# A change to a kernel

A Trainium2 kernel in raw Bass. Each change is traced through the code before it is run; then its result is given, and at the end why.

## The inputs

From the reference program:

~~~python
kernel_name = 'mk_vit_tower_d1_tok_img256_r4_b56edf'
~~~

The reference program's inputs, by name, type and shape:

~~~text
x: float32 [8, 64, 128, 64]
L0_tok_W: float32 [64, 1152]
L0_attn_w_qkv: float32 [64, 1536]
L0_attn_w_out: float32 [512, 64]
L0_attn_b_out: float32 [64]
L0_ffn_router_w1: float32 [64, 32]
L0_ffn_router_b1: float32 [32]
L0_ffn_router_w2: float32 [32, 6]
L0_ffn_router_b2: float32 [6]
L0_ffn_expert_w1: float32 [6, 64, 64]
L0_ffn_expert_b1: float32 [6, 64]
L0_ffn_expert_w2: float32 [6, 64, 64]
L0_ffn_expert_b2: float32 [6, 64]
L0_ffn_expert_w3: float32 [6, 64, 64]
L0_ffn_expert_b3: float32 [6, 64]
~~~

## The kernel

This version passes the check below. Parts that the changes do not touch are left out, as marked.

~~~python
from contextlib import ExitStack
import numpy as np
import concourse.bass as bass
from concourse import mybir
F32 = mybir.dt.float32
F32R = mybir.dt.float32r
ALU = mybir.AluOpType
ACT = mybir.ActivationFunctionType
AX = mybir.AxisListType
B, C, T, V = 8, 64, 128, 64
PATCH, STRIDE = 16, 8
NP = (T + STRIDE - PATCH) // STRIDE + 1
FREQ = PATCH // 2 + 1
D = 64
TOK = V * NP
P = 128
NT = TOK // P
CH = 512
NK = CH // P
H = 8
E = 6
PAIRS = E // 2
UNITS = PAIRS * 2
RH = 32
EPS = 1e-5
CG = 4
FOLD_K = CG * 2 * FREQ
WROWS = 32
FOLD_PARTS = (("fold", PATCH * CG), ("wfold", C // CG * D))
FIRST_PARTS = (("ident", P), ("wkv", 2 * H * D))
HEADS_PARTS = (("wqT", 4 * D), ("wo", 4 * D))
REST_PARTS = (("w1", E * D), ("w2", PAIRS * P), ("w3", PAIRS * D), ("rw1", P), ("b_out", D),
              ("b1", PAIRS), ("b2", PAIRS), ("rb1", 1), ("rw2", E), ("rb2", E),
              ("b3", D), ("sel", PAIRS * P), ("lower", E * E), ("halves", 2))
def width(parts):
    return sum(w for _, w in parts)
# ... lines 37 to 43 left out
    def __init__(self, register, scale, offset):
        self.register, self.scale, self.offset = register, scale, offset
    def __add__(self, n):
        return Count(self.register, self.scale, self.offset + n)
    def __sub__(self, n):
        return self + -n
    def __mul__(self, n):
        return Count(self.register, self.scale * n, self.offset * n)
    __rmul__ = __mul__
def value(n):
    return n.register * n.scale + n.offset if isinstance(n, Count) else n
def drain(i):
    return not isinstance(i, Count) and i >= B - 1
def last_step(i):
    return not isinstance(i, Count) and i == B
# ... lines 59 to 82 left out
def build(nc, x, fold_in, first_in, heads_in, rest_in, out):
    with ExitStack() as ctx:
        def sb(name, shape, dt=F32):
            return ctx.enter_context(nc.sbuf_tensor(name, shape, dt))
        def sem(name):
            return ctx.enter_context(nc.semaphore(name))
        bank = [ctx.enter_context(nc.psum_tensor(f"bank{n}", [P, CH], F32)) for n in range(8)]
# ... lines 90 to 96 left out
        def z2_ps(u, i):
            return bank[0] if drain(i) and u % 2 else bank[5]
# ... lines 99 to 102 left out
        def outturn_ps(i):
            return bank[3] if last_step(i) else bank[2] if drain(i) else bank[6]
# ... lines 105 to 175 left out
        before = sb("before", [P, NT, E, E])
        outrank = sb("outrank", [P, NT, E, E])
        wsplit = sb("wsplit", [P, NT, WROWS], F32R)
# ... lines 179 to 184 left out
        lnst = {s: {n: sb(f"ln{s}_{n}", [P, NT] + ([6] if n == "stats" else []))
                    for n in ("stats", "diff", "m2", "diff2", "var", "std", "rstd", "mean")}
                for s in "ab"}
        centred = sb("centred", [P, NT, D])
        zeros = sb("zeros", [P, P])
        taps_dram = nc.dram_tensor("taps_dram", [PATCH, C, D], F32, kind="Internal").ap()
# ... lines 191 to 204 left out
        hT_ready = sem("hT_ready")
# ... lines 206 to 208 left out
        lna = sem("lna")
        lna_std = sem("lna_std")
# ... lines 211 to 228 left out
        lnb = sem("lnb")
        lnb_std = sem("lnb_std")
# ... lines 231 to 235 left out
        route = sem("route")
        route_exp = sem("route_exp")
        w_turned = sem("w_turned")
# ... lines 239 to 250 left out
        LN_VAR = NT + 5
        LN_NORMED = NT + 9
        LN_STEPS = LN_NORMED + 2
        ROUTE_STEPS = 20
        def wait(eng, s, count):
            if isinstance(count, Count) or count > 0:
                eng.wait_ge(s, value(count))
        def steps(eng, step):
            step(-2, True, False, False, False)
            step(-1, True, True, False, False)
            step(0, True, True, True, False)
            step(1, True, True, True, True)
            with eng.Fori(0, B - 4) as n:
                step(Count(n, 1, 2), True, True, True, True)
            step(B - 2, False, True, True, True)
            step(B - 1, False, False, True, True)
            step(B, False, False, False, True)
# ... lines 268 to 273 left out
        def _(sp):
            def load_x(b):
                xt = patches_of(b)
                b = value(b)
                for j in range(2):
                    src = x[b, :, :, :].rearrange("c (m q) v -> c m (q v)", q=STRIDE)
                    sp.dma_start(xt[64 * j:64 * j + 64, 0:NP].rearrange("c m s v -> c m (s v)"),
                                 src[:, :, 4 * j * V:(4 * j + 4) * V]).then_inc(x_loaded, 16)
                    sp.dma_start(xt[64 * j:64 * j + 64, NP],
                                 x[b, :, T - 1, :].unsqueeze(1).broadcast_to([C, 4, V])
                                 ).then_inc(x_loaded, 16)
            sp.dma_start(fold_all[:, :], fold_in).then_inc(fold_loaded, 16)
            load_x(0)
            sp.wait_ge(taps_copied, 1)
            rows = PATCH * CG
            for n in range(2):
                sp.dma_start(taps_dram.rearrange("t (g n c) o -> n (t g) (c o)", g=CG, n=2)[n],
                             taps_sb[n * rows:(n + 1) * rows, :]).then_inc(taps_stored, 16)
            sp.wait_ge(taps_stored, 32)
            for j in range(2):
                for half in range(2):
                    first = half * STRIDE + 4 * j
                    sp.dma_start(tap[64 * j:64 * j + 64, half],
                                 taps_dram[first:first + 4].rearrange("s c o -> c s o")
                                 ).then_inc(taps_loaded, 16)
            sp.dma_start(heads_all[:, :], heads_in).then_inc(heads_loaded, 16)
            sp.dma_start(rest_all[:, :], rest_in).then_inc(rest_loaded, 16)
            load_x(1)
            def step(i, do_t, do_a, do_b, do_c, more=True):
                if do_t and do_a and more:
                    sp.wait_ge(tok_done, value(i + 3))
                    load_x(i + 3)
                if do_c:
                    sp.wait_ge(out_ready, value(i))
                    for a in range(2):
                        dst = out[value(i - 1)].rearrange("(v c a k) o -> a v c (k o)", c=2, a=2, k=NK)
                        sp.dma_start(dst[a], out_sb[64 * a:64 * a + 64].rearrange(
                            "v c k o -> v c (k o)")).then_inc(out_stored, 16)
            step(-2, True, False, False, False)
            step(-1, True, True, False, False)
            step(0, True, True, True, False)
            step(1, True, True, True, True)
            with sp.Fori(0, B - 5) as n:
                step(Count(n, 1, 2), True, True, True, True)
            step(B - 3, True, True, True, True, more=False)
            step(B - 2, False, True, True, True)
            step(B - 1, False, False, True, True)
            step(B, False, False, False, True)
            sp.wait_ge(out_stored, 2 * 16 * B)
        @block.tensor
        def _(pe):
# ... lines 325 to 338 left out
            def head_products():
# ... lines 340 to 353 left out
                last.then_inc(prep_mul, 1)
            def tokens(b, part):
                if part == 0:
                    pe.wait_ge(x_loaded, value(64 * b + 64))
                for n in (2 * part, 2 * part + 1):
                    half, s = n // 4, n % 4
                    for c in range(2):
                        last = pe.matmul(tok_ps[64 * c:64 * c + 64, :], tap[:, half, s, :],
                                         patches_of(b)[:, 8 * c + half:8 * c + half + 8, s, :],
                                         start=(n == 0), stop=(n == 7))
                if part == 3:
                    last.then_inc(tok_done, 1)
            def scaled_products(b):
                pe.wait_ge(moment_copied, value(b + 1))
                pe.wait_ge(squared, value(2 * NT * b + 2 * NT))
                for h in range(H):
                    last = pe.matmul(u_ps[64 * (h % 2):64 * (h % 2) + 64, (h // 2) * D:(h // 2 + 1) * D],
                                     moment[:, h * D:(h + 1) * D], vo[:, h % 2, h // 2, :],
                                     start=True, stop=True)
                last.then_inc(u_done, 1)
            def gate_matrix(b):
                pe.wait_ge(u_copied, value(b + 1))
                for q in range(4):
                    last = pe.matmul(g_ps[:, 0:D], qkT[:, q].rearrange("p c i -> p (c i)"),
                                     u_sb[:, q, :], start=(q == 0), stop=(q == 3))
                last.then_inc(g_done, 1)
            def attention(b):
                pe.wait_ge(g_split, value(2 * b + 2))
                for n in range(NT):
                    for g in (g_h, g_l):
                        last = pe.matmul(y_ps[:, group(n) * D:(group(n) + 1) * D],
                                         xnT[:, n * P:(n + 1) * P], g[:, :],
                                         start=(g is g_h), stop=(g is g_l))
                last.then_inc(y_done, 1)
            def step(i, do_t, do_a, do_b, do_c):
                t, a, b, c = i + 2, i + 1, i, i - 1
                def turn_h():
                    pe.wait_ge(hT_ready, value(a + 1))
                    wait(pe, squared, 2 * NT * a)
                    for k in range(NK):
                        last = pe.transpose(hturn_ps[:, k * P:(k + 1) * P], hT[:, k * P:(k + 1) * P],
                                            ident_sb[:, :])
                    last.then_inc(h_turned, 1)
                def turn_weights():
                    if not do_b:
                        pe.wait_ge(route, ROUTE_STEPS * B)
                    for k in range(NK):
                        last = pe.transpose(wturn_ps[0:2 * WROWS, k * P:(k + 1) * P],
                                            wsplit[:, 2 * k:2 * k + 2, :].bitcast(F32), ident_sb[:, :])
                    last.then_inc(w_turned, 1)
                def first(u, c=c):
                    pair, ch = u // 2, u % 2
                    if u == 0:
                        wait(pe, hid2_ready, UNITS * c)
                    elif u == 1 and drain(i) and c == b:
                        pe.wait_ge(hidw_ready, UNITS * c)
                    elif u == 1:
                        wait(pe, out_ready, c)
                    elif u == 2:
                        wait(pe, outT_ready, c)
                    else:
                        pe.wait_ge(hid1_ready, value(UNITS * c + u - 2))
                    for w in (w1_h, w1_l):
                        last = pe.matmul(f_ps[u % 3][:, :], w[:, pair * P:(pair + 1) * P],
                                         fT[:, ch * CH:(ch + 1) * CH],
                                         start=(w is w1_h), stop=(w is w1_l))
                    last.then_inc(z1_done, 1)
                def second(u, c=c):
                    if u < 2:
                        pe.wait_ge(hid1_ready, value(UNITS * c + 4))
                    if drain(i):
                        pe.wait_ge(hid2_ready, UNITS * c + max(u - 1, 0))
                    elif u > 0:
                        pe.wait_ge(hid2_ready, value(UNITS * c + u))
                    pe.matmul(z2_ps(u, i)[:, :], w2_sb[:, u // 2, :], hid1[u][:, :],
                              start=True, stop=True).then_inc(z2_done, 1)
                def spread(u):
                    pair, ch = u // 2, u % 2
                    if u == 0:
                        pe.wait_ge(hid1_ready, value(UNITS * c + 5))
                        pe.wait_ge(wT_ready, value(c + 1))
                    elif not last_step(i):
                        pe.wait_ge(hidw_ready, value(UNITS * c + (u - 1 if drain(i) else u)))
                    elif u == 3:
                        pe.wait_ge(out_ready, c)
                    elif u == 4:
                        pe.wait_ge(hid2_ready, UNITS * B)
                    r = slice(WROWS * ch, WROWS * ch + 2 * E)
                    pe.matmul(wb_ps(u, i)[:, :], sel_r[r, pair * P:(pair + 1) * P], wT[r, :],
                              start=True, stop=True).then_inc(wb_done, 1)
                def third(pair):
                    if pair == 0:
                        pe.matmul(z3_ps[:, :], b3_st[:, :], wT[:, :], start=True, stop=False)
                    pe.wait_ge(hidw_ready, value(UNITS * c + 2 * pair + 2))
                    for ch in range(2):
                        pe.matmul(z3_ps[64 * ch:64 * ch + 64, :], w3_sb[:, pair, :],
                                  hidw[(2 * pair + ch) % 4][:, :], start=False,
                                  stop=(pair == PAIRS - 1)).then_inc(z3_done, 1)
                def turn_out():
                    pe.wait_ge(outT_ready, value(c + 1))
                    if drain(i):
                        pe.wait_ge(h2_ready, B)
                    for k in range(NK):
                        last = pe.transpose(outturn_ps(i)[:, k * P:(k + 1) * P], outT[:, k * P:(k + 1) * P],
                                            ident_sb[:, :])
                    last.then_inc(out_turned, 1)
                def turn_f():
                    pe.wait_ge(lnb, value(LN_STEPS * b + LN_STEPS))
                    if do_c:
                        pe.wait_ge(wT_ready, value(c + 1))
                    for ch in range(2):
                        for k in range(NK):
                            last = pe.transpose(fturn_ps[ch][:, k * P:(k + 1) * P],
                                                f_split[:, group(ch * NK + k), :].bitcast(F32),
                                                ident_sb[:, :])
                        last.then_inc(f_turned, 1)
                def router_hidden():
                    pe.wait_ge(fT_ready, value(2 * b + 2))
                    for ch in range(2):
                        for w in (rw1_h, rw1_l):
                            last = pe.matmul(rh_ps[ch][:, :], w[:, :], fT[:, ch * CH:(ch + 1) * CH],
                                             start=(w is rw1_h), stop=(w is rw1_l))
                        last.then_inc(rh_done, 1)
                def logits():
                    pe.wait_ge(rh_ready, value(2 * b + 2))
                    for n in range(NT):
                        last = pe.matmul(logit_ps[:, group(n) * 8:group(n) * 8 + E],
                                         rhid[:, n * P:(n + 1) * P], rw2_sb[:, :], start=True, stop=True)
                    last.then_inc(logits_done, 1)
                def turn_xn():
                    pe.wait_ge(lna, value(LN_STEPS * a + LN_STEPS))
                    if do_b:
                        pe.wait_ge(u_copied, value(b + 1))
                    for ch in range(2):
                        for k in range(NK):
                            last = pe.transpose(xturn_ps[ch][:, k * P:(k + 1) * P],
                                                xn_split[:, group(ch * NK + k), :].bitcast(F32),
                                                ident_sb[:, :])
                        last.then_inc(xn_turned, 1)
                def keys(n):
                    for half in range(2):
                        m = 2 * n + half
                        if m == 0:
                            pe.wait_ge(xnT_ready, value(2 * a + 2))
                        elif m == 2:
                            if do_b:
                                pe.wait_ge(h2_ready, value(b + 1))
                        elif m >= 3:
                            pe.wait_ge(squared, value(2 * NT * a + m - 2))
                        for w in (wkv_h, wkv_l):
                            last = pe.matmul(bank[m % 3][:, :], xnT[:, n * P:(n + 1) * P],
                                             w[:, half * H:(half + 1) * H, :],
                                             start=(w is wkv_h), stop=(w is wkv_l))
                        last.then_inc(kv_done, 1)
                def moments(n, a=a):
                    if n == 0:
                        if do_b:
                            pe.wait_ge(route, value(ROUTE_STEPS * b + 1))
                    pe.wait_ge(scaled_ready, value(NT * a + n + 2))
                    for tile in (n, n + 1):
                        r = 64 * (tile % 2)
                        pe.matmul(moment_ps[r:r + 64, :], xn[:, group(tile), :], scaled[tile % 4][:, :, :],
                                  start=(n == 0), stop=(n == NT - 2)).then_inc(moment_done, 1)
                if not do_a and do_t:
                    for part in range(4):
                        tokens(t, part)
                    return
                if not do_a and not do_b:
                    turn_weights()
                    second(4)
                    second(5)
                    for u in range(UNITS):
                        spread(u)
                    for pair in range(PAIRS):
                        third(pair)
                    turn_out()
                    return
                if do_a:
                    turn_h()
                if not do_b:
                    head_products()
                    for part in range(4):
                        tokens(t, part)
                    pe.wait_ge(prep, PREP_STEPS)
                if do_b and not do_c:
                    pe.wait_ge(prep_act, 4)
                if do_c:
                    turn_weights()
                    first(0)
                if do_b:
                    moments(NT - 2, b)
                if do_c:
                    first(1)
                if do_b:
                    scaled_products(b)
                if do_c:
                    first(2)
                if do_b:
                    gate_matrix(b)
                if do_c:
                    first(3)
                    first(4)
                if do_b:
                    attention(b)
                if do_c:
                    first(5)
                if drain(i):
                    for u in range(3):
                        second(u)
                        spread(u)
                    turn_f()
                    second(3)
                    spread(3)
                    router_hidden()
                    third(0)
                    second(4)
                    spread(4)
                    logits()
                    second(5)
                    spread(5)
                    third(1)
                    third(2)
                    first(0, b)
                    first(1, b)
                    turn_out()
                    for u in range(2, UNITS):
                        first(u, b)
                    for u in range(4):
                        second(u, b)
                    return
                turn_xn()
                if do_c:
                    second(0)
                    spread(0)
                keys(0)
                if do_c:
                    second(1)
                    spread(1)
                keys(1)
                if do_c:
                    second(2)
                    spread(2)
                if do_b:
                    turn_f()
                keys(2)
                if do_c:
                    third(0)
                if do_b:
                    router_hidden()
                keys(3)
                if do_c:
                    second(3)
                    spread(3)
                if do_b:
                    logits()
                    pe.wait_ge(rh_ready, value(2 * b + 2))
                if do_t and do_b:
                    tokens(t, 0)
                keys(4)
                if do_c:
                    third(1)
                    second(4)
                    spread(4)
                if do_t and do_b:
                    tokens(t, 1)
                keys(5)
                moments(0)
                if do_t and do_b:
                    tokens(t, 2)
                if do_c:
                    second(5)
                    spread(5)
                keys(6)
                if do_t and do_b:
                    tokens(t, 3)
                keys(7)
                if do_c:
                    third(2)
                moments(2)
                moments(4)
                if do_c:
                    turn_out()
            steps(pe, step)
        @block.scalar
        def _(act):
            act.dma_start(first_all[:, :], first_in).then_inc(first_loaded, 16)
            act.wait_ge(taps_mul, 1)
            nc.scalar.activation(taps_sb[:, :], f_ps[0][:, :], ACT.Copy).then_inc(taps_copied, 1)
            act.wait_ge(prep_turned, 1)
            nc.scalar.activation(wkvT[:, :, :, :], f_ps[2][:, :].rearrange(
                "p (a q j) -> p a q j", a=2, q=4), ACT.Copy).then_inc(prep_act, 1)
            def copy_heads():
                act.wait_ge(prep_mul, 2)
                nc.scalar.activation(qkT[:, :, :, :], bank[4][:, 0:4 * D].rearrange(
                    "p (q i) -> p q i", q=4).unsqueeze(2).broadcast_to([P, 4, 2, D]), ACT.Copy,
                    scale=1.0 / TOK).then_inc(prep_act, 1)
                for n in range(2):
                    nc.scalar.activation(vo[:, n], bank[5 + n][:, 0:4 * D].rearrange(
                        "p (q o) -> p q o", q=4), ACT.Copy).then_inc(prep_act, 1)
            def step(i, do_t, do_a, do_b, do_c):
                t, a, b, c = i + 2, i + 1, i, i - 1
                def square(n):
                    for half in range(2):
                        m = 2 * n + half
                        act.wait_ge(kv_done, value(2 * NT * a + m + 1))
                        if half == 0:
                            wait(act, reduced, NT * a + n - 3)
                        nc.scalar.activation(squares[n % 4][:, half * H:(half + 1) * H, :],
                                             bank[m % 3][:, :].rearrange("p (h d) -> p h d", d=D),
                                             ACT.Square).then_inc(squared, 1)
                def std(n):
                    act.wait_ge(varred, value(NT * a + n + 2))
                    nc.scalar.activation(stdprod[:, n:n + 2, :], varprod[:, n:n + 2, :],
                                         ACT.Sqrt).then_inc(std_ready, 1)
                def relu1(u, c=c):
                    act.wait_ge(z1_done, value(UNITS * c + u + 1))
                    wait(act, z2_done, UNITS * (c - 1) + u + 1)
                    nc.scalar.activation(hid1[u][:, :], f_ps[u % 3][:, :], ACT.Relu,
                                         bias=b1_sb[:, u // 2:u // 2 + 1]).then_inc(hid1_ready, 1)
                def relu2(u, c=c):
                    act.wait_ge(z2_done, value(UNITS * c + u + 1))
                    wait(act, hidw_ready, UNITS * (c - 1) + u + 1)
                    nc.scalar.activation(hid2[u][:, :], z2_ps(u, i)[:, :], ACT.Relu,
                                         bias=b2_sb[:, u // 2:u // 2 + 1]).then_inc(hid2_ready, 1)
                def keep_h2():
                    wait(act, out_ready, c)
                    nc.scalar.activation(h2_keep[:, :, :], h2[:, :, :], ACT.Copy).then_inc(h2_kept, 1)
                def router_exp(count, dst, src):
                    act.wait_ge(route, value(ROUTE_STEPS * b + count))
                    nc.scalar.activation(rt[dst][:, :, :], rt[src][:, :, :], ACT.Exp).then_inc(route_exp, 1)
                def copy_f():
                    for ch in range(2):
                        act.wait_ge(f_turned, value(2 * b + ch + 1))
                        nc.scalar.activation(fT[:, ch * CH:(ch + 1) * CH], fturn_ps[ch][:, :],
                                             ACT.Copy).then_inc(fT_ready, 1)
                def router_relu():
                    for ch in range(2):
                        act.wait_ge(rh_done, value(2 * b + ch + 1))
                        wait(act, logits_done, b)
                        nc.scalar.activation(rhid[:, ch * CH:(ch + 1) * CH], rh_ps[ch][0:RH, :], ACT.Relu,
                                             bias=rb1_sb[:, 0:1]).then_inc(rh_ready, 1)
                def copy_out():
                    act.wait_ge(z3_done, value(UNITS * c + UNITS))
                    wait(act, out_turned, c)
                    nc.scalar.activation(outT[:, :], z3_ps[:, :], ACT.Copy).then_inc(outT_ready, 1)
                def copy_tokens():
                    act.wait_ge(tok_done, value(t + 1))
                    wait(act, h_turned, t)
                    nc.scalar.activation(hT[:, :].rearrange("p (k a v) -> p a k v", k=NK, a=2),
                                         tok_ps[:, :].rearrange("p (a k v) -> p a k v", k=NK, a=2),
                                         ACT.Copy).then_inc(hT_ready, 1)
                def norm_std(chain, count, st, ready):
                    act.wait_ge(chain, value(count + LN_VAR))
                    nc.scalar.activation(st["std"][:, :], st["var"][:, :], ACT.Sqrt).then_inc(ready, 1)
                if do_a:
                    act.wait_ge(h_turned, value(a + 1))
                    wait(act, bias_added, a)
                    wait(act, lna, LN_STEPS * a)
                    nc.scalar.activation(h_tok[:, :, :], hturn_ps[:, :].rearrange("p (g o) -> p g o", o=D),
                                         ACT.Copy).then_inc(h_ready, 1)
                if do_c:
                    act.wait_ge(w_turned, value(c + 1))
                    wait(act, z3_done, UNITS * c)
                    nc.scalar.activation(wT[:, :], wturn_ps[0:2 * WROWS, :], ACT.Copy).then_inc(wT_ready, 1)
                if do_c and do_b:
                    relu1(0)
                if do_b:
                    act.wait_ge(moment_done, value(NT * b + NT))
                    wait(act, u_done, b)
                    nc.scalar.activation(moment[:, :], moment_ps[:, :], ACT.Copy).then_inc(moment_copied, 1)
                if do_c and do_b:
                    relu1(1)
                if do_b:
                    act.wait_ge(u_done, value(b + 1))
                    wait(act, g_done, b)
                    nc.scalar.activation(u_sb[:, :, :], u_ps[:, 0:4 * D].rearrange(
                        "p (q o) -> p q o", q=4), ACT.Copy).then_inc(u_copied, 1)
                if do_a:
                    norm_std(lna, LN_STEPS * a, lnst["a"], lna_std)
                if do_a and not do_b:
                    copy_heads()
                if do_c and not do_b:
                    relu2(4)
                    relu2(5)
                if do_c:
                    keep_h2()
                if do_c and not do_b:
                    copy_out()
                    return
                if do_t and not do_a:
                    copy_tokens()
                    return
                if do_c:
                    for u in range(2, 6):
                        relu1(u)
                if drain(i):
                    relu2(0)
                    relu2(1)
                    norm_std(lnb, LN_STEPS * b, lnst["b"], lnb_std)
                    relu2(2)
                    copy_f()
                    relu2(3)
                    router_relu()
                    relu2(4)
                    relu2(5)
                    router_exp(3, "exp", "shifted")
                    copy_out()
                    for u in range(3):
                        relu1(u, b)
                    router_exp(14, "exp2", "shifted2")
                    for u in range(3, UNITS):
                        relu1(u, b)
                    for u in range(4):
                        relu2(u, b)
                    return
                for ch in range(2):
                    act.wait_ge(xn_turned, value(2 * a + ch + 1))
                    nc.scalar.activation(xnT[:, ch * CH:(ch + 1) * CH], xturn_ps[ch][:, :],
                                         ACT.Copy).then_inc(xnT_ready, 1)
                if do_c:
                    relu2(0)
                if do_b:
                    norm_std(lnb, LN_STEPS * b, lnst["b"], lnb_std)
                square(0)
                if do_c:
                    relu2(1)
                square(1)
                if do_c:
                    relu2(2)
                if do_b:
                    copy_f()
                square(2)
                std(0)
                if do_b:
                    router_relu()
                square(3)
                if do_c:
                    relu2(3)
                std(2)
                if do_b:
                    router_exp(3, "exp", "shifted")
                square(4)
                if do_c:
                    relu2(4)
                if do_b:
                    router_exp(14, "exp2", "shifted2")
                square(5)
                if do_c:
                    relu2(5)
                square(6)
                std(4)
                if do_t:
                    copy_tokens()
                square(7)
                if do_c:
                    copy_out()
                std(6)
            steps(act, step)
        @block.gpsimd
        def _(pool):
            pool.wait_ge(rest_loaded, 16)
            def step(i, do_t, do_a, do_b, do_c):
                a = i + 1
                if do_a:
                    pool.wait_ge(h_ready, value(a + 1))
                    wait(pool, h2_ready, a)
                    nc.gpsimd.tensor_tensor(h_bias[:, :, :], h_tok[:, :, :],
                                            bout_bc[:, :].unsqueeze(1).broadcast_to([P, NT, D]),
                                            ALU.add).then_inc(bias_added, 1)
                    for n in range(NT):
                        pool.wait_ge(rstd_ready, value((NT * a + 2 * (n // 2) + 2)))
                        wait(pool, moment_done, NT * a + n - 3)
                        nc.gpsimd.tensor_tensor(
                            scaled[n % 4][:, :, :],
                            xn[:, group(n), :].unsqueeze(1).broadcast_to([P, H, D]),
                            rstd_kv[:, n, :].unsqueeze(2).broadcast_to([P, H, D]),
                            ALU.mult).then_inc(scaled_ready, 1)
            steps(pool, step)
        @block.vector
        def _(dve):
# ... lines 834 to 868 left out
            def norm_stats(src, st, chain, base):
                for g in range(NT):
                    vec.bn_stats(st["stats"][:, g, :], src[:, g, :]).then_inc(chain, 1)
                dve.wait_ge(chain, value(base + NT))
                s = st["stats"]
                vec.tensor_tensor(st["diff"][:, :], s[:, :, 1], s[:, :, 4], ALU.subtract).then_inc(chain, 1)
                vec.tensor_tensor(st["m2"][:, :], s[:, :, 2], s[:, :, 5], ALU.add).then_inc(chain, 1)
                dve.wait_ge(chain, value(base + NT + 2))
                vec.scalar_tensor_tensor(st["diff2"][:, :], st["diff"][:, :], D / 4.0, st["diff"][:, :],
                                         ALU.mult, ALU.mult).then_inc(chain, 1)
                dve.wait_ge(chain, value(base + NT + 3))
                vec.tensor_tensor(st["var"][:, :], st["m2"][:, :], st["diff2"][:, :], ALU.add).then_inc(chain, 1)
                dve.wait_ge(chain, value(base + NT + 4))
                vec.tensor_scalar(st["var"][:, :], st["var"][:, :], 1.0 / D, EPS, ALU.mult,
                                  ALU.add).then_inc(chain, 1)
                vec.scalar_tensor_tensor(st["mean"][:, :], st["diff"][:, :], -0.5, s[:, :, 1], ALU.mult,
                                         ALU.add).then_inc(chain, 1)
                dve.wait_ge(chain, value(base + NT + 6))
                vec.tensor_tensor(centred[:, :, :], src[:, :, :], bcast_d(st["mean"][:, :]),
                                  ALU.subtract).then_inc(chain, 1)
            def norm(dst, split, st, chain, base, std_sem, std_count):
                dve.wait_ge(std_sem, value(std_count))
                vec.reciprocal(st["rstd"][:, :], st["std"][:, :]).then_inc(chain, 1)
                dve.wait_ge(chain, value(base + NT + 8))
                vec.tensor_tensor(dst[:, :, :], centred[:, :, :], bcast_d(st["rstd"][:, :]),
                                  ALU.mult).then_inc(chain, 1)
                dve.wait_ge(chain, value(base + LN_NORMED))
                vec.tensor_copy(split[:, :, 0:D], dst[:, :, :]).then_inc(chain, 1)
                dve.wait_ge(chain, value(base + LN_NORMED + 1))
                vec.tensor_tensor(split[:, :, D:2 * D], dst[:, :, :], split[:, :, 0:D].bitcast(F32),
                                  ALU.subtract).then_inc(chain, 1)
            def routing(b, part):
                base = ROUTE_STEPS * b
                done = [(0, 3, 14)[part]]
                def then(ins):
                    ins.then_inc(route, 1)
                    done[0] += 1
                def settle():
                    dve.wait_ge(route, value(base + done[0]))
                if part == 0:
                    dve.wait_ge(logits_done, value(b + 1))
# ... lines 910 to 914 left out
                    settle()
                    then(vec.tensor_tensor(rt["shifted"][:, :, :], rt["logit"][:, :, :], bcast_e(rs["max"][:, :]),
                                           ALU.subtract))
                elif part == 1:
                    dve.wait_ge(route_exp, value(2 * b + 1))
                    then(vec.tensor_reduce(rs["sum"][:, :], rt["exp"][:, :, :], AX.X, ALU.add))
                    settle()
                    then(vec.reciprocal(rs["rsum"][:, :], rs["sum"][:, :]))
                    settle()
                    then(vec.tensor_tensor(rt["prob"][:, :, :], rt["exp"][:, :, :], bcast_e(rs["rsum"][:, :]),
                                           ALU.mult))
                    settle()
# ... lines 927 to 932 left out
                    then(vec.tensor_tensor(before[:, :, :, :], equal[:, :, :, :], lower_bc[:, :].rearrange(
                        "p (i j) -> p i j", i=E).unsqueeze(1).broadcast_to([P, NT, E, E]), ALU.mult))
                    settle()
                    then(vec.tensor_tensor(outrank[:, :, :, :], above[:, :, :, :], before[:, :, :, :], ALU.add))
                    settle()
                    then(vec.tensor_reduce(rt["rank"][:, :, :], outrank[:, :, :, :], AX.X, ALU.add))
                    settle()
                    then(vec.tensor_scalar(rt["chosen"][:, :, :], rt["rank"][:, :, :], 1.5, None, ALU.is_lt))
                    then(vec.tensor_tensor(rt["shifted2"][:, :, :], rt["prob"][:, :, :], bcast_e(rs["pmax"][:, :]),
                                           ALU.subtract))
                else:
                    dve.wait_ge(route_exp, value(2 * b + 2))
                    then(vec.tensor_tensor(rt["kept"][:, :, :], rt["exp2"][:, :, :], rt["chosen"][:, :, :],
                                           ALU.mult))
                    settle()
                    then(vec.tensor_reduce(rs["sum2"][:, :], rt["kept"][:, :, :], AX.X, ALU.add))
                    settle()
                    then(vec.reciprocal(rs["rsum2"][:, :], rs["sum2"][:, :]))
                    settle()
                    then(vec.tensor_tensor(rt["weight"][:, :, :], rt["kept"][:, :, :], bcast_e(rs["rsum2"][:, :]),
                                           ALU.mult))
                    settle()
                    parts = wsplit[:, :, 0:4 * E].rearrange("p g (r q e) -> p g r q e", r=2, q=2)
                    twice = rt["weight"][:, :, :].unsqueeze(2).broadcast_to([P, NT, 2, E])
                    then(vec.tensor_copy(parts[:, :, :, 0, :], twice))
                    settle()
                    then(vec.tensor_tensor(parts[:, :, :, 1, :], twice, parts[:, :, :, 0, :].bitcast(F32),
                                           ALU.subtract))
                    assert done[0] == ROUTE_STEPS
            def step(i, do_t, do_a, do_b, do_c):
                a, b, c = i + 1, i, i - 1
                def reduce(n):
                    dve.wait_ge(squared, value(2 * NT * a + 2 * n + 2))
                    vec.tensor_reduce(sumsq[:, n, :], squares[n % 4][:, :, :], AX.X,
                                      ALU.add).then_inc(reduced, 1)
                def vars_of(n):
                    dve.wait_ge(reduced, value(NT * a + n + 2))
                    vec.tensor_scalar(variance[:, n:n + 2, :], sumsq[:, n:n + 2, :], 1.0 / D, EPS,
                                      ALU.mult, ALU.add).then_inc(varred, 1)
                    dve.wait_ge(varred, value(NT * a + n + 1))
                    vec.tensor_tensor(varprod[:, n:n + 2, :], variance[:, n:n + 2, 0:H],
                                      variance[:, n:n + 2, H:2 * H], ALU.mult).then_inc(varred, 1)
                def rstd(n):
                    dve.wait_ge(std_ready, value((NT // 2) * a + n // 2 + 1))
                    vec.reciprocal(rstd_kv[:, n:n + 2, :], stdprod[:, n:n + 2, :]).then_inc(rstd_ready, 2)
                def weigh(u):
                    dve.wait_ge(hid2_ready, value(UNITS * c + u + 1))
                    dve.wait_ge(wb_done, value(UNITS * c + u + 1))
                    wait(dve, z3_done, UNITS * c + u - 3)
                    vec.tensor_tensor(hidw[u % 4][:, :], hid2[u][:, :], wb_ps(u, i)[:, :],
                                      ALU.mult).then_inc(hidw_ready, 1)
                def output():
                    dve.wait_ge(out_turned, value(c + 1))
                    dve.wait_ge(h2_kept, value(c + 1))
                    wait(dve, out_stored, 32 * c)
                    vec.tensor_tensor(out_sb[:, :, :, :].rearrange("p c k o -> p k c o"),
                                      outturn_ps(i)[:, :].rearrange("p (k c o) -> p k c o", k=NK, c=2),
                                      h2_keep[:, :, :].rearrange("p (k c) o -> p k c o", c=2),
                                      ALU.add).then_inc(out_ready, 1)
                if do_a:
                    dve.wait_ge(h_ready, value(a + 1))
                    norm_stats(h_tok, lnst["a"], lna, LN_STEPS * a)
                if do_b:
                    dve.wait_ge(g_done, value(b + 1))
                    wait(dve, y_done, b)
                    vec.tensor_copy(g_h[:, :], g_ps[:, 0:D]).then_inc(g_split, 1)
                    dve.wait_ge(g_split, value(2 * b + 1))
                    vec.tensor_tensor(g_l[:, :], g_ps[:, 0:D], g_h[:, :].bitcast(F32),
                                      ALU.subtract).then_inc(g_split, 1)
                if do_a:
                    wait(dve, moment_done, NT * a)
                    wait(dve, scaled_ready, NT * a)
                    norm(xn, xn_split, lnst["a"], lna, LN_STEPS * a, lna_std, a + 1)
                if do_b:
                    dve.wait_ge(y_done, value(b + 1))
                    dve.wait_ge(bias_added, value(b + 1))
                    wait(dve, h2_kept, b)
                    vec.tensor_tensor(h2[:, :, :], y_ps[:, :].rearrange("p (g o) -> p g o", o=D),
                                      h_bias[:, :, :], ALU.add).then_inc(h2_ready, 1)
                    dve.wait_ge(h2_ready, value(b + 1))
                    norm_stats(h2, lnst["b"], lnb, LN_STEPS * b)
                if do_c:
                    weigh(0)
                if do_b:
                    wait(dve, f_turned, 2 * b)
                    norm(f_tok, f_split, lnst["b"], lnb, LN_STEPS * b, lnb_std, b + 1)
                if do_c:
                    weigh(1)
                if not do_a:
                    if do_c:
                        weigh(2)
                        weigh(3)
                    if do_b:
                        routing(b, 0)
                    if do_c:
                        weigh(4)
                        weigh(5)
                    if do_b:
                        routing(b, 1)
                    if do_c:
                        output()
                    if do_b:
                        routing(b, 2)
                    return
                reduce(0)
                if do_c:
                    weigh(2)
                reduce(1)
                vars_of(0)
                reduce(2)
                rstd(0)
                reduce(3)
                vars_of(2)
                if do_c:
                    weigh(3)
                rstd(2)
                if do_b:
                    routing(b, 0)
                reduce(4)
                if do_b:
                    routing(b, 1)
                if do_c:
                    weigh(4)
                reduce(5)
                vars_of(4)
                if do_b:
                    routing(b, 2)
                if do_c:
                    weigh(5)
                reduce(6)
                rstd(4)
                reduce(7)
                vars_of(6)
                rstd(6)
                if do_c:
                    output()
            steps(dve, step)
PREP_STEPS = 17
def kernel(**inputs):
# ... lines 1072 to 1105 left out
    def packed(names, height):
        array = np.zeros((height, width(names)), np.float32)
        for name, _ in names:
            array[:len(parts[name]), columns(names, name)] = parts[name]
        return array
    laid = {"x": g["x"], "fold": packed(FOLD_PARTS, FOLD_K), "first": packed(FIRST_PARTS, P),
            "heads": packed(HEADS_PARTS, P), "rest": packed(REST_PARTS, P)}
    nc = bacc.Bacc("TRN2", target_bir_lowering=False, num_devices=1)
    arrays, args = {}, []
    for name, array in laid.items():
        array = np.ascontiguousarray(array)
        arrays[f"in_{name}"] = array
        args.append(nc.dram_tensor(f"in_{name}", array.shape, F32, kind="ExternalInput").ap())
    out = nc.dram_tensor("out", (B, TOK, D), F32, kind="ExternalOutput").ap()
# ... lines 1120 to 1123 left out
~~~

## The check

Each version is built for the chip and then run in the instruction-level simulator with its race detector on. The run must end, and the outputs must be finite and agree with the reference within bounds. A version can fail by a data race, a semaphore race, a deadlock, NaN or inf, wrong values, a read of memory that it has not written, or a refusal by the build. The simulator fills memory that was never written with NaN and refuses most reads of bytes that still belong to an earlier tile.

## Change 1, to the kernel above

~~~diff
--- before.py
+++ after.py
@@ -461,6 +461,8 @@
                     pe.wait_ge(lnb, value(LN_STEPS * b + LN_STEPS))
                     if do_c:
                         pe.wait_ge(wT_ready, value(c + 1))
+                    else:
+                        pe.wait_ge(hT_ready, b + 3)
                     for ch in range(2):
                         for k in range(NK):
                             last = pe.transpose(fturn_ps[ch][:, k * P:(k + 1) * P],
@@ -536,7 +538,30 @@
                         tokens(t, part)
                     pe.wait_ge(prep, PREP_STEPS)
                 if do_b and not do_c:
+                    moments(NT - 2, b)
+                    tokens(t, 0)
                     pe.wait_ge(prep_act, 4)
+                    scaled_products(b)
+                    turn_xn()
+                    tokens(t, 1)
+                    gate_matrix(b)
+                    keys(0)
+                    tokens(t, 2)
+                    attention(b)
+                    tokens(t, 3)
+                    for n in range(1, 4):
+                        keys(n)
+                    turn_f()
+                    keys(4)
+                    router_hidden()
+                    keys(5)
+                    logits()
+                    keys(6)
+                    moments(0)
+                    keys(7)
+                    moments(2)
+                    moments(4)
+                    return
                 if do_c:
                     turn_weights()
                     first(0)
@@ -607,24 +632,24 @@
                 if do_b:
                     logits()
                     pe.wait_ge(rh_ready, value(2 * b + 2))
-                if do_t and do_b:
+                if do_t and do_c:
                     tokens(t, 0)
                 keys(4)
                 if do_c:
                     third(1)
                     second(4)
                     spread(4)
-                if do_t and do_b:
+                if do_t and do_c:
                     tokens(t, 1)
                 keys(5)
                 moments(0)
-                if do_t and do_b:
+                if do_t and do_c:
                     tokens(t, 2)
                 if do_c:
                     second(5)
                     spread(5)
                 keys(6)
-                if do_t and do_b:
+                if do_t and do_c:
                     tokens(t, 3)
                 keys(7)
                 if do_c:
@@ -711,6 +736,8 @@
                     wait(act, lna, LN_STEPS * a)
                     nc.scalar.activation(h_tok[:, :, :], hturn_ps[:, :].rearrange("p (g o) -> p g o", o=D),
                                          ACT.Copy).then_inc(h_ready, 1)
+                if do_b and not do_c:
+                    norm_std(lna, LN_STEPS * a, lnst["a"], lna_std)
                 if do_c:
                     act.wait_ge(w_turned, value(c + 1))
                     wait(act, z3_done, UNITS * c)
@@ -728,7 +755,7 @@
                     wait(act, g_done, b)
                     nc.scalar.activation(u_sb[:, :, :], u_ps[:, 0:4 * D].rearrange(
                         "p (q o) -> p q o", q=4), ACT.Copy).then_inc(u_copied, 1)
-                if do_a:
+                if do_a and (do_c or not do_b):
                     norm_std(lna, LN_STEPS * a, lnst["a"], lna_std)
                 if do_a and not do_b:
                     copy_heads()
@@ -770,6 +797,26 @@
                     act.wait_ge(xn_turned, value(2 * a + ch + 1))
                     nc.scalar.activation(xnT[:, ch * CH:(ch + 1) * CH], xturn_ps[ch][:, :],
                                          ACT.Copy).then_inc(xnT_ready, 1)
+                if do_b and not do_c:
+                    square(0)
+                    norm_std(lnb, LN_STEPS * b, lnst["b"], lnb_std)
+                    copy_tokens()
+                    square(1)
+                    square(2)
+                    std(0)
+                    square(3)
+                    copy_f()
+                    std(2)
+                    square(4)
+                    router_relu()
+                    square(5)
+                    std(4)
+                    router_exp(3, "exp", "shifted")
+                    square(6)
+                    square(7)
+                    router_exp(14, "exp2", "shifted2")
+                    std(6)
+                    return
                 if do_c:
                     relu2(0)
                 if do_b:
@@ -795,9 +842,9 @@
                 square(4)
                 if do_c:
                     relu2(4)
+                square(5)
                 if do_b:
                     router_exp(14, "exp2", "shifted2")
-                square(5)
                 if do_c:
                     relu2(5)
                 square(6)
@@ -992,18 +1039,18 @@
                 if do_a:
                     dve.wait_ge(h_ready, value(a + 1))
                     norm_stats(h_tok, lnst["a"], lna, LN_STEPS * a)
-                if do_b:
+                def split_g():
                     dve.wait_ge(g_done, value(b + 1))
                     wait(dve, y_done, b)
                     vec.tensor_copy(g_h[:, :], g_ps[:, 0:D]).then_inc(g_split, 1)
                     dve.wait_ge(g_split, value(2 * b + 1))
                     vec.tensor_tensor(g_l[:, :], g_ps[:, 0:D], g_h[:, :].bitcast(F32),
                                       ALU.subtract).then_inc(g_split, 1)
-                if do_a:
+                def norm_a():
                     wait(dve, moment_done, NT * a)
                     wait(dve, scaled_ready, NT * a)
                     norm(xn, xn_split, lnst["a"], lna, LN_STEPS * a, lna_std, a + 1)
-                if do_b:
+                def add_attention():
                     dve.wait_ge(y_done, value(b + 1))
                     dve.wait_ge(bias_added, value(b + 1))
                     wait(dve, h2_kept, b)
@@ -1011,11 +1058,44 @@
                                       h_bias[:, :, :], ALU.add).then_inc(h2_ready, 1)
                     dve.wait_ge(h2_ready, value(b + 1))
                     norm_stats(h2, lnst["b"], lnb, LN_STEPS * b)
-                if do_c:
-                    weigh(0)
-                if do_b:
+                def norm_b():
                     wait(dve, f_turned, 2 * b)
                     norm(f_tok, f_split, lnst["b"], lnb, LN_STEPS * b, lnb_std, b + 1)
+                if do_b and not do_c:
+                    norm_a()
+                    split_g()
+                    add_attention()
+                    reduce(0)
+                    norm_b()
+                    reduce(1)
+                    vars_of(0)
+                    reduce(2)
+                    rstd(0)
+                    reduce(3)
+                    vars_of(2)
+                    reduce(4)
+                    rstd(2)
+                    reduce(5)
+                    vars_of(4)
+                    routing(b, 0)
+                    rstd(4)
+                    reduce(6)
+                    routing(b, 1)
+                    reduce(7)
+                    vars_of(6)
+                    routing(b, 2)
+                    rstd(6)
+                    return
+                if do_b:
+                    split_g()
+                if do_a:
+                    norm_a()
+                if do_b:
+                    add_attention()
+                if do_c:
+                    weigh(0)
+                if do_b:
+                    norm_b()
                 if do_c:
                     weigh(1)
                 if not do_a:
~~~

### Trace

1. The diff, in order.
   - `turn_f`: without `do_c`, waits `hT_ready >= b + 3`.
   - PE step 0: a dedicated sequence (moments 6, tokens, `scaled_products`, `turn_xn`, `gate_matrix`, `keys(0)`, `attention`, remaining keys, router, moments), then return.
   - The four later `tokens` calls now require `do_c`.
   - ACT: `norm_std(lna)` moves before the `moment` copy at step 0; a dedicated step-0 tail; in steady steps `square(5)` goes before `router_exp(14)`.
   - DVE: blocks become `split_g`, `norm_a`, `add_attention`, `norm_b`; step 0 gets its own order.

2. Which steps take the new branch? `do_b and not do_c` holds only for `step(0, True, True, True, False)`, so t=2, a=1, b=0. Steps 1 and later have `do_c` with `do_b`, so tokens still run there. Step -1 runs all four parts itself. Each `tokens` part is issued once, so the `tok_done` count holds.

3. Tokens at step 0. `x_loaded >= 64*2+64 = 192` needs `load_x(2)`, which SP issues in step -1 after `tok_done >= 2`; PE made that in its step -1. `turn_h` waits `hT_ready >= 2`, so `tok_ps` of t=1 has been read before `tokens(2, 0)`. ACT `copy_tokens` waits `tok_done >= 3` and `h_turned >= 2`, both reachable. `turn_f` waits `hT_ready >= 3`, made by that copy, before writing `fturn_ps`. The bank map is left out; the reuse that this wait guards is ordered.

4. Does the start of step 0 deadlock? DVE runs `norm_stats(h_tok)` after `h_ready >= 2`. ACT then takes Sqrt and raises `lna_std` to 2, now ahead of the `moment` copy. DVE `norm_a` waits `moment_done >= 8` and `scaled_ready >= 8`; `moments(6, 0)` gives the former and Pool's step -1 the latter. `turn_xn` needs the complete `lna` chain and `u_copied >= 1`. `scaled_products` gives `u_done`, and ACT copies it before its `xnT` copies. `gate_matrix` then gives `g_done = 1`, `split_g` gives `g_split = 2`, and `attention` can run. No cycle.

5. Middle and end of step 0.
   - `keys(1)` m=2 waits `h2_ready >= 1`, from `add_attention`. m=3 waits `squared >= 17`, from `square(0)`.
   - m=7 waits 21, the first half of `square(2)`; ACT reaches it after the lnb Sqrt, `copy_tokens` and `square(1)`.
   - `square(4)` waits `reduced >= 9`, from DVE `reduce(0)`. m=9 waits `squared >= 23`, the first half of `square(3)`.
   - `router_hidden` follows `keys(4)`; ACT `router_relu` follows `square(4)`. `logits` follows `keys(5)`, whose m=11 waits 25, from `square(4)`.
   - DVE `routing(0, 0)` follows `vars_of(4)`, so ACT `std(4)` is not held by it. `rstd(4)` waits `std_ready >= 7`, reached.
   - `keys(7)` m=15 waits `squared >= 29`, the first half of `square(6)`. `router_exp(14)` comes after `square(7)`, and `routing(0, 2)` after `reduce(7)`. `moments(0)` waits `route >= 1` and `scaled_ready >= 10`; Pool gets `rstd_ready >= 10` from `rstd(0)`. `moments(4)` waits 14, which needs `rstd(4)` only.
   All of these are satisfiable.

6. Steady swap on ACT: `square(5)` needs `kv_done` for m=10 and m=11 and `reduced >= 8a+2`. PE `keys(5)` depends on `squared`, not on `router_exp(14)`. DVE makes that `reduced` count through `reduce(1)`, before routing. This closes.

7. Are the PSUM banks safe with `turn_xn` before `gate_matrix`? `keys(0)` writes banks 0 and 1 after `xnT_ready >= 4`. `turn_xn` itself waits `u_copied`, which guards `u_ps`. The placement of `g_ps` is not printed, so a conflict between `g_ps` and the xturn or key banks cannot be decided and is not counted.

8. What SBUF data moves with `turn_xn`? ACT writes `nc.scalar.activation(xnT[:, ch * CH:(ch + 1) * CH], xturn_ps[ch][:, :]`: one tensor, indexed only by `ch`, with no slot by sample. `attention(b)` reads `xnT[:, n * P:(n + 1) * P]` against `g_h` and `g_l`. Before the change, step i ran `attention(b=i)` and only then `turn_xn` for a=i+1, so `xnT` still held sample i from the previous step.

9. Does anything at step 0 keep sample 0 in `xnT` until attention? At step -1, a=0, ACT leaves sample 0 there (`xnT_ready` 2). In the new step 0, `turn_xn` transposes `xn_split` of a=1, ACT rewrites both halves (`xnT_ready` 4), and `keys(0)` m=0 waits `xnT_ready >= 2*1+2 = 4`. `attention(0)` follows `keys(0)` on PE. The keys want sample 1, which is right for them. The attention product wants sample 0, but reads sample 1 on every schedule.

10. Would this be flagged as a race? The rewrite is finished before `attention` starts, because PE waited for it. Earlier readers of `xnT`, the step -1 keys, precede `turn_xn` on PE; the Trainium skill's TensorE page states that matmuls start and complete in program order, and ACT waits `xn_turned`. The accesses are ordered but the contents are wrong: g from sample 0 is multiplied by the tokens of sample 1.

11. How far does it spread? `y_ps` goes to `add_attention`, then to `h2` of sample 0, its norm, the router's top-2 choice (`rank < 1.5`), the experts and the residual `h2_keep`. All tokens of `out[0]` are affected. Everything stays finite. Steps 1 onwards keep attention before `turn_xn`, so samples 1 to 7 are right.

12. Weighing. Waits and counts close with no deadlock, and no unwritten bytes are read. An unprinted `g_ps` bank leaves a small chance of a conflict. The certain fault is `attention(0)` reading the overwritten `xnT`; a discrete expert choice downstream makes the difference unlikely to stay within bounds. The forecast is wrong values in the first sample.

Verdict before the run: it gives wrong values (chance of passing: 6 in 100).

### Result

The version failed with a data race.

~~~text
RaceCondition: Single-core race (core 0)
WRITE(wsplit) without proper synchronization with prior op READ(wsplit) which is PE instruction #237, but this WRITE is only synchronized with PE instructions through #228.
Prior Instruction I-444 :  PE Matmult out=[dt.float32@bank3_set:[[512, 64], [1, 128]]] in=[dt.float32@first_all_set:[[1152, 128], [1, 128]], dt.float32@wsplit_set:[[256, 128], [1, 64]]] start_tensor_calc=True stop_tensor_calc=True is_transpose=True tile_size=(128, 64) tile_position=(0, 0) 
Current Instruction I-2479 : DVE TensorCopy wait:S[route]>=18 out=[dt.float32r@wsplit_set:[[256, 128], [32, 8], [12, 2], [1, 6]]] in=[dt.float32@rt_weight_set:[[48, 128], [6, 8], [0, 2], [1, 6]]]  update:S[route]++1
~~~

## Trying a fix

The message sets DVE's copy into `wsplit` (`route` >= 18, so `routing(0, 2)`) against PE transpose #237. That is likely the first transpose of step 1's `turn_weights`, four `turn_h` and four `moments` instructions after #228, the last of `keys(7)`. With `do_b`, `turn_weights` has no wait on `route`; `moments(4)` ordered it through Pool and `rstd(4)`, which followed `routing(b, 2)`. The change's `rstd(4)` before `routing(b, 0)` breaks that chain. PE needs all `ROUTE_STEPS * (c + 1)` counts; waiting at the reader keeps the new DVE order and covers every step. Separately, trace steps 8 and 9 hold: `attention(0)` reads sample 1's `xnT`, so `turn_xn` and `keys(0)` must follow it.

~~~diff
--- before.py
+++ after.py
@@ -396,6 +396,5 @@
                     last.then_inc(h_turned, 1)
                 def turn_weights():
-                    if not do_b:
-                        pe.wait_ge(route, ROUTE_STEPS * B)
+                    pe.wait_ge(route, value(ROUTE_STEPS * (c + 1)))
                     for k in range(NK):
                         last = pe.transpose(wturn_ps[0:2 * WROWS, k * P:(k + 1) * P],
@@ -543,10 +542,10 @@
                     pe.wait_ge(prep_act, 4)
                     scaled_products(b)
-                    turn_xn()
                     tokens(t, 1)
                     gate_matrix(b)
-                    keys(0)
                     tokens(t, 2)
                     attention(b)
+                    turn_xn()
+                    keys(0)
                     tokens(t, 3)
                     for n in range(1, 4):
~~~

At step 1 PE waits for `route >= 20`, which DVE reaches in step 0 without PE's step 1; the last step still waits for 160. `attention(0)` now reads sample 0, and its own wait, `g_split`, does not need `turn_xn`. `copy_tokens` still gets `tok_done` after `keys(0)`, so no cycle appears. The remaining risk is a PSUM bank in left-out lines, though the attention, `turn_xn`, `keys(0)` order matches the passing kernel. A pass is likely. Chance of passing: 88 in 100.

The patched version passed the check.

The run confirms both edits together; neither was tested alone, and the patched version was not run on a chip. The `route` wait cures the fault; in steps 2 to 7 it repeats order already there, and in the last step it takes the place of the wait for 160. One statement is false: `rstd(4)` does not come "before `routing(b, 0)`" but after it, ahead of `routing(b, 1)` and `routing(b, 2)`. Given up: `turn_xn()` and `keys(0)` ahead of `attention(b)`.

## Why change 1 failed

A DVE increment that reaches PE through Pool can vouch for what DVE issued before it, and for nothing that DVE issued later. Pool's `scaled` for tiles 4 and 5 waits `rstd_ready >= 14`, so `scaled_ready >= 14` vouches for `routing(0, 2)` only while that precedes `rstd(4)`. A chip could be harmed: the Trainium skill's architecture page says that engines synchronise only through semaphores, so sample 0 could use wrong weights (not run).

The trace in hindsight. Step 5 names counts that can be reached, but it stops there. It wrote "`moments(4)` waits 14, which needs `rstd(4)` only" and treated that as good, because only deadlock was being tested. No step asked which later reader lived on the order that this wait used to imply, and `turn_weights` was never visited, though its `if not do_b:` limits its own `route` wait to the last step. Step 12's "Waits and counts close with no deadlock" does not establish data ordering; its forecast of wrong values missed the race. Its "no unwritten bytes are read" was not established either: the message puts a read of `wsplit` ahead of the first copy of the weights into it, and whether left-out lines fill `wsplit` earlier is not printed. Step 2's "Steps 1 and later have `do_c` with `do_b`" is false of the last step, which has `do_c` alone; that step runs no tokens, so nothing turned on it.

Steps 8 to 10 describe a separate fault that the code supports. The patched version moves `turn_xn()` and `keys(0)` behind `attention(b)`, so it does not have that fault. The effect on values was never seen, since the race ended the run. Ranking it first assumed that the other orderings held.

To carry over. When a change moves a producer's instructions past another increment on the same engine, list every access on other engines that conflicts with the moved instructions (a read of what they write, or a write to what they read or write), has no wait of its own for them and was covered only through that increment, including accesses in later pipeline steps.
